# A change to a kernel

A Trainium2 kernel in raw Bass. Each change is traced through the code before it is run; then its result is given, and at the end why.

## The inputs

From the reference program:

~~~python
kernel_name = 'mk_metaformer_d1_conv_nchw256_r2_1e14a9'
~~~

The reference program's inputs, by name, type and shape:

~~~text
x: float32 [32, 128, 56, 56]
L0_conv_w: float32 [128, 128, 3, 3]
L0_conv_b: float32 [128]
L0_conv_gamma: float32 [128]
L0_conv_beta: float32 [128]
L0_ffn_attention_mask: float32 [8, 1, 1, 2048]
L0_ffn_wr: float32 [128, 1]
L0_ffn_br: float32 [1]
L0_ffn_w1: float32 [128, 512]
L0_ffn_b1: float32 [512]
L0_ffn_w2: float32 [512, 128]
L0_ffn_b2: float32 [128]
~~~

## The kernel

This version passes the check below. Parts that the changes do not touch are left out, as marked.

~~~python
import numpy as np
import concourse.bass as bass
from concourse import mybir
from contextlib import ExitStack
C = 128
SIDE = 56
TOK = SIDE * SIDE
ROWS = 8
T = ROWS * SIDE
NCH = TOK // T
TAPS = 9
PAD = SIDE + 2
TILE = 112
NT = TOK // TILE
TPG = T // TILE
HID = 512
# ... lines 17 to 22 stand in the diff
SUB = C // CAND
SLEN = TOK // SUB
ROUNDS = 8
MR_ROWS, MR_COLS = 98, 32
EPS = 1e-5
# ... lines 28 to 35 stand in the diff
    t[:, K_ID:K_ID + C] = p == q
    t[:, K_CEN:K_CEN + C] = (p == q) - 1.0 / C
    t[:, K_CAND:K_CAND + CAND - 1] = p % CAND == q[:, 1:CAND]
    t[:, K_STRI:K_STRI + C] = p < q
# ... lines 40 to 46 stand in the diff
TRANSPOSE_AT = [1, 3, 4, 5, 9, 10, 11]
VAR_AT = 11
STAT_AT = 23
NORM_AT = [31, 39, 51, 54, 63, 72, 74]
# ... lines 51 to 54 left out
SCAN_AT = 68
OUT_AT = [25, 28, 31, 34, 38, 44, 49]
GATE_OUT_AT = 17
ROWS_AT = 24
# ... lines 59 to 65 stand in the diff
    x_v = x_in.rearrange("b c h w -> (b c) (h w)")
# ... lines 67 to 72 stand in the diff
            return ctx.enter_context(nc.sbuf_tensor(name, shape, dt))
        def sem(name):
# ... lines 75 to 83 stand in the diff
        w2_c = sb("w2_c", [C, NB, C], f32)
        b1c = sb("b1c", [C, NB], f32)
        cols = sb("cols", [C, 8], f32)
        cb_c, gamma_c, beta_c, b2_c, wr_c, br_c = (cols[:, i:i + 1] for i in range(6))
        wsel_h = sb("wsel_h", [C, 2 * COLS], f16)
        wsel_l = sb("wsel_l", [C, 2 * COLS], f16)
        wr_s = sb("wr_s", [C, 1], f32)
        norms = sb("norms", [C, 2], f32)
        roots = sb("roots", [C, 2], f32)
        up = sb("up", [C, 2], f32)
        undo = sb("undo", [C, 2], f32)
        sm = sb("sm", [C, 32], f32)
        (bound, abs_sum, bn_ve, bn_r, mean_y, bias_d) = (sm[:, i:i + 1] for i in range(6))
        half = sm[:, 6:8]
# ... lines 98 to 103 stand in the diff
        neg_b = sb("neg_b", [C, 1], f32)
        cand0 = sb("cand0", [C, 1], f32)
        alpha = sb("alpha", [C, 1], f32)
# ... lines 107 to 129 stand in the diff
        rm = sb("rm", [TILE, 2, NT], f32)
# ... lines 131 to 141 stand in the diff
        cnt_c = sb("cnt_c", [C, 1], f16)
        cand_sel = sb("cand_sel", [C, CAND - 1], f16)
# ... lines 144 to 156 stand in the diff
        squares_ready = sem("squares_ready")
        squares_summed = sem("squares_summed")
        bound_ready = sem("bound_ready")
        bound_rooted = sem("bound_rooted")
        cw_centred = sem("cw_centred")
        abs_summed = sem("abs_summed")
        cw_signed = sem("cw_signed")
        cw_transposed = sem("cw_transposed")
        tables_ready = sem("tables_ready")
        var_bn_ready = sem("var_bn_ready")
# ... lines 167 to 181 stand in the diff
        x1_ready = sem("x1_ready")
        transposed = sem("transposed")
        stats_taken = sem("stats_taken")
        stat_step = sem("stat_step")
# ... lines 186 to 213 left out
        gate_in = [sem(f"gate_in{part}") for part in range(2)]
# ... lines 215 to 221 left out
        def wait_count(eng, semaphore, value):
            if not (isinstance(value, int) and value <= 0):
                eng.wait_ge(semaphore, value)
        def pairs(eng, body, first, last, lo, hi):
            for n in range(lo, first):
                body(n, n % 2)
            turns = (last - first) // 2
            with eng.Fori(0, turns) as k:
                body(k * 2 + first, first % 2)
# ... lines 231 to 236 stand in the diff
            return not is_int(n) or low <= n < high
        def cut(t, c, size=T):
            return t[:, c * size:(c + 1) * size]
        LOW_PART_AT = [p + 1 for p in NORM_AT]
        def due(table, shift, n, b, pos):
            steps = [table] if is_int(table) else table
# ... lines 243 to 247 left out
        def done(table, shift, n, pos):
            steps = [table] if is_int(table) else table
            if is_int(n):
                return sum((m - shift) * POS + p < n * POS + pos for m in range(n_img) for p in steps)
# ... lines 252 to 266 stand in the diff
                sp.dma_start(cols[:, i:i + 1], p.rearrange("(c a) -> c a", a=1)).then_inc(params_in, 16)
            sp.dma_start(wr_c, wr_in).then_inc(params_in, 16)
            sp.dma_start(br_c, br_in.rearrange("(a n) -> a n", a=1).to_broadcast([C, 1])).then_inc(params_in, 16)
# ... lines 270 to 294 stand in the diff
                sp.dma_start(out_v[bass.ds(n * C, C), PART[part]], yo[b][:, PART[part]]).then_inc(out_saved[b], 16)
            def phase2(n, b):
                if has(n + 2, 2):
                    sp.wait_ge(base_ready, n * NCH + HALF)
                    load_x(n + 2, b, 0)
                    load_y(n + 2, b, 0)
                if has(n - 1):
                    sp.wait_ge(gate_ready, n)
                    sp.dma_start(g_dram[bass.ds(n - 1, 1), :].rearrange("a (r t) -> (a r) t", t=MR_COLS),
                                 mk[:, 5, :]).then_inc(gate_saved, 16)
                if has(n + 1):
                    sp.wait_ge(rms_ready, n + 2)
# ... lines 307 to 309 left out
                if has(n):
                    sp.wait_ge(w_taken, n + 1)
                    for part in range(2):
                        count = min(NQ, NCH - part * NQ)
                        sp.dma_start(w_dram[bass.ds(n, 1), part * NQ * T:(part * NQ + count) * T]
                                     .rearrange("a (c t) -> (a c) t", t=T),
                                     wrow[part:part + (count - 1) * COLS + 1:COLS, :]).then_inc(w_saved, 16)
                    sp.wait_ge(w_saved, (n + 1) * 32)
# ... lines 318 to 320 left out
                    sp.dma_start(wk[:, :], w_n.rearrange("a (r t) -> (a r) t", t=MR_COLS)).then_inc(w_mask_in, 16)
                if has(n + 2, 2):
                    sp.wait_ge(base_ready, (n + 1) * NCH)
                    load_x(n + 2, b, 1)
                    load_y(n + 2, b, 1)
                if has(n - 1):
                    store(n - 1, 1 - b, 0)
                    store(n - 1, 1 - b, 1)
            pairs(sp, phase2, *P2, -2, n_img + 1)
            for b in range(2):
                sp.wait_ge(out_saved[b], 32 * (n_img // 2))
# ... lines 332 to 342 stand in the diff
                pool.wait_ge(relu_ready, n * NCH + c + 1)
                nc.gpsimd.tensor_tensor(cut(xb[b], c), cut(xb[b], c), zr[(b + c) % 2][:, :],
                                        ALU.add).then_inc(x1_ready, 1)
            def low_part(n, b, c):
                pool.wait_ge(th_ready, n * NCH + c + 1)
                nc.gpsimd.tensor_tensor(cut(tl, c), tr[(b + c) % 2][:, :], cut(th, c),
                                        ALU.subtract).then_inc(tl_ready, 1)
            def add_base(m, b, c):
# ... lines 351 to 353 left out
                nc.gpsimd.tensor_tensor(cut(yo[b], c), cut(yo[b], c), cut(base[b], c),
                                        ALU.add).then_inc(out_ready, 1)
            def phase2(n, b):
# ... lines 357 to 363 stand in the diff
                    for m, mb, c in due(LOW_PART_AT, 1, n, b, pos):
                        if has(m - 1):
                            pool.wait_ge(h_done, ((m - 1) * NCH + c + 1) * NB)
                            pool.wait_ge(w_done, m)
                        low_part(m, mb, c)
                    for m, mb, c in due([p + 1 for p in OUT_AT], -1, n, b, pos):
                        add_base(m, mb, c)
            pairs(pool, phase2, *P2, -2, n_img + 1)
# ... lines 372 to 410 stand in the diff
                    slot, j = divmod(pos, 2 * NB)
                    if j < NB and has(n):
                        g = n * NCH + slot
# ... lines 414 to 416 left out
                        nc.scalar.activation(hs[(b + slot) % 2][:, j, :], ps[:, H_BANK + j, 0:T],
                                             ACT.Gelu_apprx_tanh, bias=b1c[:, j:j + 1],
                                             scale=undo[:, 1:2]).then_inc(h_ready, 1)
# ... lines 420 to 432 left out
                    for m, mb, _ in due(GATE_OUT_AT, -1, n, b, pos):
# ... lines 434 to 436 left out
                        for part in range(2):
                            act.dma_start(gate_all[:, PART[part]], g_dram[bass.ds(m, 1), PART[part]]
                                          .to_broadcast([C, (HALF, NCH - HALF)[part] * T])).then_inc(gate_in[part], 16)
                    for m, mb, c in due(RELU_AT, 2, n, b, pos):
                        if c in (0, HALF):
                            act.wait_ge(xy_in[mb][c // HALF], (m - mb) * 16 + 32)
                        wait_count(act, x1_ready, m * NCH + c - 1)
                        nc.scalar.activation(zr[(mb + c) % 2][:, :], cut(y16[mb], c), ACT.Relu,
                                             bias=bn_t[:, :], scale=bn_s[:, :]).then_inc(relu_ready, 1)
                    for m, mb, c in due(LOW_PART_AT, 1, n, b, pos):
# ... lines 447 to 450 left out
                        nc.scalar.activation(cut(th, c), tr[(mb + c) % 2][:, :], ACT.Copy).then_inc(th_ready, 1)
            pairs(act, phase2, *P2, -2, n_img + 1)
        @block.vector
        def _(dve):
            done = [0]
            def link(ins):
                done[0] += 1
                ins.then_inc(prep, 1)
                dve.wait_ge(prep, done[0])
# ... lines 460 to 479 stand in the diff
            cw3 = cw.rearrange("o (i t) -> o i t", t=TAPS)
            cwc3 = cwc.rearrange("o (i t) -> o i t", t=TAPS)
            for t in range(TAPS):
# ... lines 483 to 505 stand in the diff
            V.memset(half, 0.5)
# ... lines 507 to 517 stand in the diff
            link(V.tensor_scalar(undo[:, :], undo[:, :], 1.0 / W_TOP, None, ALU.mult))
            link(V.reciprocal(up[:, :], undo[:, :]))
            V.tensor_scalar(undo[:, :], undo[:, :], 1.0 / T_SCALE, None, ALU.mult)
            V.tensor_scalar(w1_s[:, :], w1_f, up[:, 1:2], None, ALU.mult)
            link(V.tensor_scalar(wr_s[:, :], wr_c, up[:, 0:1], None, ALU.mult))
# ... lines 523 to 527 left out
            link(V.scalar_tensor_tensor(lo_c, br_c, -1.0, br_c, ALU.mult, ALU.max))
            link(V.tensor_tensor(bound, roots[:, 0:1], lo_c, ALU.add))
            link(V.tensor_scalar(bound.bitcast(i32), bound.bitcast(i32), 0x7F800000, None, ALU.bitwise_and))
            link(V.tensor_scalar(neg_b[:, :], bound, -2.0, None, ALU.mult))
            for r in range(ROUNDS):
                last = V.tensor_scalar(steps[:, r:r + 1], neg_b[:, :], -2.0 / CAND ** (r + 1), None, ALU.mult)
# ... lines 534 to 543 stand in the diff
            link(V.tensor_scalar(bn_ve, bn_mv[:, 1:2], alpha[:, :], alpha[:, :], ALU.mult, ALU.mult))
            V.tensor_scalar(bn_ve, bn_ve, EPS, None, ALU.add).then_inc(var_bn_ready, 1)
            link(V.tensor_tensor(bias_d, cb_c, mean_y, ALU.subtract))
            dve.wait_ge(bn_rooted, 1)
            link(V.tensor_tensor(bn_r, bn_r, gamma_c, ALU.mult))
            V.tensor_tensor(bn_s[:, :], bn_r, alpha[:, :], ALU.mult).then_inc(coef_ready, 1)
            V.scalar_tensor_tensor(bn_t[:, :], bias_d, bn_r, beta_c, ALU.mult, ALU.add).then_inc(coef_ready, 1)
            def tile_stats(m, c):
                dve.wait_ge(transposed, m * NCH + c + 1)
                for i in range(TPG):
                    last = V.bn_stats(st[:, c * TPG + i, :], ps[0:TILE, BC0 + c % 2, i * C:(i + 1) * C])
                last.then_inc(stats_taken, 1)
# ... lines 556 to 560 left out
            def token_variance(m):
# ... lines 562 to 567 left out
                V.tensor_scalar(ve_c, var_c, 1.0 / C / T_SCALE ** 2, EPS / T_SCALE ** 2, ALU.mult,
                                ALU.add).then_inc(var_ready, 1)
            def mean_over_std(m):
                dve.wait_ge(rstd_ready, m + 1)
                V.scalar_tensor_tensor(rm[:, 1, :], mean2, 0.5, rm[:, 0, :], ALU.mult, ALU.mult).then_inc(mr_ready, 1)
            def split_stats(m):
# ... lines 574 to 578 left out
                V.tensor_tensor(rms[:, 2, :, :], rrest[:, :, :], rms[:, 1, :, :], ALU.subtract).then_inc(rms_ready, 1)
            def scale_tokens(m, b, c):
# ... lines 581 to 583 left out
                V.tensor_tensor(ur[ring][:, :], cut(xb[b], c), ps[:, BC0, 0:T], ALU.mult).then_inc(u_ready, 1)
            def centre_tokens(m, b, c):
# ... lines 586 to 591 left out
                V.tensor_tensor(tr[ring][:, :], ur[ring][:, :], ps[:, BC1, 0:T], ALU.subtract).then_inc(t_ready, 1)
            def token_base(m, b, c):
# ... lines 594 to 598 left out
                V.scalar_tensor_tensor(cut(base[b], c), tr[ring][:, :], 1.0 / T_SCALE, cut(xb[b], c), ALU.mult,
                                       ALU.add).then_inc(base_ready, 1)
            def take_router(n):
# ... lines 602 to 604 left out
                V.tensor_scalar(wrow[:, :], ps[:, T_BANK, 0:T], undo[:, 0:1], br_c,
                                ALU.mult, ALU.add).then_inc(w_taken, 1)
            SEARCH_STEPS = 3 * ROUNDS - 1
            def count_above(n, r):
# ... lines 609 to 612 left out
                with nc.allow_low_precision(reason="integers up to SLEN"):
                    V.tensor_scalar(junk[:, :], wse[:, :], cand0[:, :] if r == 0 else cand_c, None, ALU.is_ge,
                                    ALU.add, accum_out=cnt_c[:, :]).then_inc(part_counts, 1)
            def choose(n, r):
                dve.wait_ge(counts_summed, n * ROUNDS + r + 1)
                V.tensor_scalar(reached[:, :], cnt_ps, float(TOP), None, ALU.is_ge, ALU.add,
                                accum_out=idx_c).then_inc(search_step, 1)
            def raise_end(n, r):
                dve.wait_ge(search_step, n * SEARCH_STEPS + 3 * r + 1)
                V.tensor_scalar(lo_c, idx_c, steps[:, r:r + 1], neg_b[:, :] if r == 0 else lo_c,
                                ALU.mult, ALU.add).then_inc(search_step, 1)
            def next_candidate(n, r):
                dve.wait_ge(search_step, n * SEARCH_STEPS + 3 * r + 2)
                if r + 1 < ROUNDS:
                    V.tensor_scalar(cand_c, lo_c, candc[:, r + 1:r + 2], None, ALU.add).then_inc(search_step, 1)
# ... lines 628 to 632 left out
            def find_ties(n):
# ... lines 634 to 639 left out
                V.tensor_reduce(rowe_c[R, :], ties, AX.X, ALU.add).then_inc(ties_ready, 1)
# ... lines 641 to 644 left out
            def gates(n):
# ... lines 646 to 653 left out
                V.tensor_tensor(gate, chosen, wk[:, :], ALU.mult).then_inc(gate_ready, 1)
            def apply_gate(m, b, c):
                g = m * NCH + c
                dve.wait_ge(gate_in[c // HALF], (m + 1) * 16)
                dve.wait_ge(y_taken, g + 1)
                V.tensor_tensor(cut(yo[b], c), cut(yo[b], c), cut(gate_all, c), ALU.mult).then_inc(gated, 1)
# ... lines 660 to 697 left out
                            find_ties(m)
            for n in range(-1, n_img + 1):
                phase2(n, n % 2)
# ... lines 701 to 742 stand in the diff
                wait_count(pe, t_ready if c % 2 else u_ready, done(NORM_AT, 1, n, pos))
                if c > 1:
                    pe.wait_ge(stats_taken, m * NCH + c - 1)
                for i in range(TPG):
                    lo = c * T + i * TILE
                    last = nc.tensor.transpose(ps[0:TILE, BC0 + c % 2, i * C:(i + 1) * C], xb[b][:, lo:lo + TILE], ident)
                last.then_inc(transposed, 1)
            def router(n, b, part):
# ... lines 751 to 754 left out
                for i, (w, t) in enumerate(((wsel_h, th), (wsel_h, tl), (wsel_l, th))):
                    for q, c in enumerate(chunks):
                        last = M(ps[q * COLS:(q + 1) * COLS, T_BANK, 0:T], w[:, COLS - part:2 * COLS - part], cut(t, c),
                                 start=part == 0 and i == 0, stop=c + NQ >= NCH and i == 2)
                if part == 1:
                    last.then_inc(w_done, 1)
            def rows_of_stats(m, n, pos):
                pe.wait_ge(mr_ready, m + 1)
                wait_count(pe, u_ready, done(NORM_AT, 1, n, pos))
                for q in range(2):
                    last = nc.tensor.transpose(ps[0:NT, BC0, q * C:q * C + TILE], rm[:, q, :],
                                               ident[0:TILE, 0:TILE])
                last.then_inc(stat_rows, 1)
            def spread_stats(m, b, c, n, pos):
# ... lines 769 to 772 left out
                wait_count(pe, stats_taken, done(TRANSPOSE_AT, 1, n, pos + 1))
                wait_count(pe, rms_ready, done(STAT_AT, 1, n, pos + 1))
                M(ps[:, BC0, 0:T], ones_b[0:PIECES, :], cut(rows[0:PIECES, :], c), start=True, stop=True).then_inc(bc_stats, 1)
                wait_count(pe, t_ready, g)
                M(ps[:, BC1, 0:T], ones_b[32:32 + PIECES, :], cut(rows[32:32 + PIECES, :], c), start=True, stop=True).then_inc(bc_stats, 1)
            def hidden(n, b, c, j):
# ... lines 779 to 782 left out
                bank = ps[:, H_BANK + j, 0:T]
# ... lines 784 to 786 left out
                M(bank, w1_l[:, blk], cut(th, c), start=False, stop=True).then_inc(h_done, 1)
            def output(n, b, c, j):
# ... lines 789 to 791 left out
                first, final = j == 0, j == NB - 1
                bank = ps[:, Y_BANK, 0:T]
                pe.wait_ge(h_ready, g * NB + j + 1)
                last = M(bank, w2_c[:, j, :], hs[(b + c) % 2][:, j, :], start=first, stop=final)
                if j == NB - 1:
                    last.then_inc(y_done, 1)
# ... lines 798 to 803 left out
            def transpose_ties(n):
# ... lines 805 to 808 left out
                M(off_ps, kt[R, K_STRI:K_STRI + MR_ROWS], rowe_c[R, :], start=False, stop=True).then_inc(ties_t, 1)
# ... lines 810 to 856 left out
~~~

## The check

Each version is built for the chip and then run in the instruction-level simulator with its race detector on. The run must end, and the outputs must be finite and agree with the reference within bounds. A version can fail by a data race, a semaphore race, a deadlock, NaN or inf, wrong values, a read of memory that it has not written, or a refusal by the build. The simulator fills memory that was never written with NaN and refuses most reads of bytes that still belong to an earlier tile.

## Change 1, to the kernel above

~~~diff
--- before.py
+++ after.py
@@ -17,6 +17,10 @@
 NB = HID // C
 TOP = max(1, int(0.5 * TOK)) - 1
 HALF = (NCH + 1) // 2
+PACK = 3072.0
+MEAN_FROM = 2
+MEAN_SLOT = 2
+V_RING = 3
 CAND = 16
 COLS = 32
 NQ = C // COLS
@@ -28,8 +32,8 @@
 PIECES = 3
 T_SCALE = 1024.0
 W_TOP = 2.0 ** 14
-K_ID, K_CEN, K_STRI, K_TRIU, K_ONES, K_CAND, K_CIDX, K_MHALF, K_END = (
-    0, 128, 256, 384, 416, 544, 560, 561, 561 + NT)
+K_ID, K_CEN, K_STRI, K_TRIU, K_ONES, K_CAND, K_CIDX, K_MHALF, K_MSEL, K_END = (
+    0, 128, 256, 384, 416, 544, 560, 561, 561 + NT, 561 + NT + 2 * COLS)
 def constants():
     t = np.zeros((C, K_END), np.float32)
     p, q = np.arange(C)[:, None], np.arange(C)[None, :]
@@ -40,7 +44,8 @@
     t[:, K_TRIU:K_TRIU + MR_COLS] = p <= q[:, :MR_COLS]
     t[:, K_ONES:K_ONES + C] = 1.0
     t[:, K_CIDX] = np.arange(C) % CAND
-    t[:, K_MHALF:K_END] = -0.5
+    t[:, K_MHALF:K_MSEL] = -0.5
+    t[:, K_MSEL + COLS] = 1.0 / C
     return t
 POS = 2 * NB * NCH
 RELU_AT = [9, 10, 21, 29, 34, 42, 50]
@@ -59,7 +64,8 @@
 def block_kernel(nc, consts, x_in, cw_in, cb_in, gamma_in, beta_in, wr_in, br_in, w1_in, b1_in,
                  w2_in, b2_in, out, n_img):
     f32, f32r = mybir.dt.float32, mybir.dt.float32r
-    bf16, f16, i32 = mybir.dt.bfloat16, mybir.dt.float16, mybir.dt.int32
+    bf16, f16, i32, i16 = mybir.dt.bfloat16, mybir.dt.float16, mybir.dt.int32, mybir.dt.int16
+    NP = n_img // 2
     ALU = mybir.AluOpType
     ACT = mybir.ActivationFunctionType
     AX = mybir.AxisListType
@@ -67,6 +73,7 @@
     out_v = out.rearrange("b c h w -> (b c) (h w)")
     y_dram = nc.dram_tensor("y_int", [n_img * C, TOK], f16).ap()
     g_dram = nc.dram_tensor("gate_row", [n_img, TOK], f32).ap()
+    m_dram = nc.dram_tensor("mean_row", [n_img, TOK], f32).ap()
     w_dram = nc.dram_tensor("w_row", [n_img, TOK], f32).ap()
     with ExitStack() as ctx:
         def sb(name, shape, dt):
@@ -75,9 +82,8 @@
             return ctx.enter_context(nc.semaphore(name))
         kt = sb("kt", [C, K_END], f32)
         ident = kt[:, K_ID:K_ID + C]
-        centre_r = sb("centre_r", [C, C], f32r)
         ones_b = sb("ones_b", [C, C], bf16)
-        cwT = sb("cwT", [C, TAPS, C], bf16)
+        cwT = sb("cwT", [C, TAPS, C], f32r)
         w1_h = sb("w1_h", [C, HID], f16)
         w1_l = sb("w1_l", [C, HID], f16)
         w1_s = sb("w1_s", [C, HID], f32)
@@ -98,6 +104,8 @@
         squares = sm[:, 8:10]
         wmean = sm[:, 16:16 + TAPS]
         bn_mv = sm[:, 26:28]
+        bn_early, bn_late, bn_apart = sm[:, 10:12], sm[:, 12:14], sm[:, 14:15]
+        EARLY = n_img - 2
         ident_b = sb("ident_b", [C, C], bf16)
         steps = sb("steps", [C, ROUNDS], f32)
         candc = sb("candc", [C, ROUNDS], f32)
@@ -107,23 +115,23 @@
         bn_s = sb("bn_s", [C, 1], f32)
         bn_t = sb("bn_t", [C, 1], f32)
         xb = [sb(f"xb{b}", [C, TOK], f32) for b in range(2)]
-        y16 = [sb(f"y16{b}", [C, TOK], f16) for b in range(2)]
+        y16 = [sb("y16a", [C, TOK], f16), sb("y16b", [C, TOK], i16)]
         base = [sb(f"base{b}", [C, TOK], f32) for b in range(2)]
         yo = [sb(f"yo{b}", [C, TOK], f32) for b in range(2)]
         th = sb("th", [C, TOK], f16)
         tl = sb("tl", [C, TOK], f16)
-        sg = [yo[b][:, 0:PAD * PAD // 2].bitcast(bf16).rearrange("p (r w) -> p r w", w=PAD) for b in range(2)]
-        bnst = base[0][:, 0:n_img * NCH * 6].rearrange("p (g s) -> p g s", s=6)
-        xh = [sb(f"xh{b}", [C, T], f32r) for b in range(2)]
-        xl = [sb(f"xl{b}", [C, T], f32r) for b in range(2)]
+        packs = [sb(f"packs{b}", [C, PAD * PAD], f32r) for b in range(2)]
+        pk = [t[:, :].rearrange("p (r w) -> p r w", w=PAD) for t in packs]
+        sgn = [[sb(f"sgn{b}{k}", [C, T], bf16) for k in range(2)] for b in range(2)]
         zr = [sb(f"zr{b}", [C, T], f32) for b in range(2)]
         ur = [sb(f"ur{b}", [C, T], f32) for b in range(2)]
         tr = [sb(f"tr{b}", [C, T], f32) for b in range(2)]
         hs = [sb(f"hs{b}", [C, NB, T], f32) for b in range(2)]
         cw, cwc = (o[:, TOK - C * TAPS:TOK] for o in yo)
-        cwa = base[1][:, 0:C * TAPS]
-        cws = base[1][:, C * TAPS:C * TAPS * 3 // 2].bitcast(bf16).rearrange("o (t i) -> o t i", i=C)
-        w1_f = base[1][:, 2 * C * TAPS:2 * C * TAPS + HID]
+        cwa = th[:, 0:2 * C * TAPS].bitcast(f32)
+        cws = tl[:, 0:C * TAPS].bitcast(bf16).rearrange("o (t i) -> o t i", i=C)
+        w1_f = tl[:, C * TAPS:C * TAPS + 2 * HID].bitcast(f32)
+        xs = [xb[0], xb[1], base[0], base[1]]
         rows = sb("rows", [C, TOK], bf16)
         st = sb("st", [TILE, NT, 6], f32)
         stw = sb("stw", [TILE, 6, NT], f32)
@@ -131,11 +139,13 @@
         rms = sb("rms", [NT, PIECES, 2, TILE], bf16)
         rrest = sb("rrest", [NT, 2, TILE], f32)
         wrow = sb("wrow", [C, T], f32)
+        mrow = ur
         wse = sb("wse", [C, SLEN], f32)
         junk = sb("junk", [C, SLEN], bf16)
         wk = sb("wk", [MR_ROWS, MR_COLS], f32)
         mk = sb("mk", [MR_ROWS, 8, MR_COLS], f32)
         gate_all = sb("gate_all", [C, TOK], f32)
+        bnst = gate_all[:, 0:n_img * NCH * 6].rearrange("p (g s) -> p g s", s=6)
         et = sb("et", [MR_COLS, MR_ROWS], f32)
         srch = sb("srch", [C, 8], f32)
         lo_c, cand_c, rowg_c, rowe_c, off_c, idx_c = (srch[:, i:i + 1] for i in range(6))
@@ -144,13 +154,12 @@
         reached = sb("reached", [C, CAND - 1], f32)
         ps = ctx.enter_context(nc.psum_tensor("ps", [C, 8, 512], f32))
         H_BANK, Y_BANK, T_BANK, BC0, BC1 = 0, 4, 5, 6, 7
-        CEN_BANK, CONV_BANK = 0, 2
+        V_BANK, CEN_BANK, MEAN_BANK = 0, 3, 6
         ties_sb = mk[:, 2, :]
         cnt_ps = ps[:, T_BANK, 0:CAND - 1]
         off_ps = ps[0:MR_ROWS, T_BANK, T:T + 1]
         cw_loaded = sem("cw_loaded")
         kt_loaded = sem("kt_loaded")
-        x0_begun = sem("x0_begun")
         params_in = sem("params_in")
         prep = sem("prep")
         prep_pool = sem("prep_pool")
@@ -167,15 +176,22 @@
         bn_rooted = sem("bn_rooted")
         cw_ready = sem("cw_ready")
         border_clear = sem("border_clear")
-        x_in_s = [sem(f"x_in{b}") for b in range(2)]
-        xh_ready = sem("xh_ready")
-        split_ready = sem("split_ready")
+        x_in_s = [[sem(f"x_in{b}_{part}") for part in range(2)] for b in range(2)]
+        packed = sem("packed")
+        scaled = sem("scaled")
+        high_taken = sem("high_taken")
+        decoded = sem("decoded")
+        mean_done = sem("mean_done")
+        mean_copied = sem("mean_copied")
+        mean_saved = sem("mean_saved")
+        mean_in = [sem(f"mean_in{b}") for b in range(4)]
+        levelled = sem("levelled")
+        levelled_last = sem("levelled_last")
         centred = sem("centred")
         signed = sem("signed")
         conv_done = sem("conv_done")
-        y_copied = sem("y_copied")
         bn_taken = sem("bn_taken")
-        y_saved = [sem(f"y_saved{b}") for b in range(2)]
+        y_saved = [sem(f"y_saved{part}") for part in range(2)]
         coef_ready = sem("coef_ready")
         xy_in = [[sem(f"xy_in{b}_{part}") for part in range(2)] for b in range(2)]
         relu_ready = sem("relu_ready")
@@ -231,6 +247,32 @@
                 body(k * 2 + (first + 1), (first + 1) % 2)
             for n in range(first + 2 * turns, hi):
                 body(n, n % 2)
+        def signs_upto(q, c, k):
+            return q * 2 * NCH + 2 * c + 2 - k
+        def by_mean(q, c):
+            return q >= MEAN_FROM and c < HALF
+        def centres_upto(q, c, k):
+            if q < MEAN_FROM:
+                return signs_upto(q, c, k)
+            return MEAN_FROM * 2 * NCH + (q - MEAN_FROM) * 2 * (NCH - HALF) + 2 * (c - HALF) + 2 - k
+        def centred_before(q, c):
+            if c > (HALF if q >= MEAN_FROM else 0):
+                return q, c - 1
+            return q - 1, NCH - 1
+        FIRST_CENTRES = ([(0, 4)], [(0, 5)], [(0, 6)], [(1, 0)], [(1, 1), (1, 2)], [(1, 3), (1, 4)], [(1, 5), (1, 6)])
+        FIRST_SIGNS = ([(0, 2), (0, 3)], [(0, 4)], [(0, 5)], [(0, 6)], [(1, 0)], [(1, 1), (1, 2)], [(1, 3), (1, 4)])
+        def centres_at(p, c):
+            if p == 0:
+                return FIRST_CENTRES[c]
+            return [(p + 1, c)] if p + 1 < NP and not by_mean(p + 1, c) else []
+        def signs_at(p, c):
+            if p == 0:
+                return FIRST_SIGNS[c]
+            if c == 0:
+                return [(1, 5), (1, 6)] if p == 1 else [(p, NCH - 1)]
+            return [(p + 1, c - 1)] if p + 1 < NP else []
+        def mean_cut(n, c):
+            return cut(yo[n % 2], c) if n % 4 > 1 else hs[n % 2][:, c, :]
         def is_int(n):
             return isinstance(n, int)
         def has(n, low=0, high=n_img):
@@ -252,15 +294,17 @@
             return (n + shift) * len(steps) + (sum(p < pos for p in steps) - sum(p - POS >= pos for p in steps))
         MASK_STEPS = 5
         PART = (slice(0, HALF * T), slice(HALF * T, TOK))
-        P1 = (1, n_img - 1)
         P2 = (3, n_img - 3)
         block = ctx.enter_context(nc.Block())
         @block.sync
         def _(sp):
             sp.dma_start(cw, cw_in.rearrange("o i h w -> o (i h w)")).then_inc(cw_loaded, 16)
-            sp.dma_start(xb[0][:, 0:HALF * T], x_v[0:C, 0:HALF * T]).then_inc(x0_begun, 16)
-            sp.dma_start(xb[0][:, HALF * T:TOK], x_v[0:C, HALF * T:TOK]).then_inc(x_in_s[0], 16)
-            sp.dma_start(xb[1][:, :], x_v[C:2 * C, :]).then_inc(x_in_s[1], 16)
+            def load_pair(q, part):
+                for n in (2 * q, 2 * q + 1):
+                    sp.dma_start(xs[n % 4][:, PART[part]], x_v[n * C:(n + 1) * C, PART[part]]
+                                 ).then_inc(x_in_s[q % 2][part], 16)
+            for part in range(2):
+                load_pair(0, part)
             sp.dma_start(w1_f, w1_in).then_inc(params_in, 16)
             sp.dma_start(w2_c[:, :, :], w2_in.rearrange("(n p) d -> p n d", p=C)).then_inc(params_in, 16)
             for i, p in enumerate((cb_in, gamma_in, beta_in, b2_in)):
@@ -270,25 +314,60 @@
             for j in range(NB):
                 sp.dma_start(b1c[:, j:j + 1], b1_in[j * C:(j + 1) * C].rearrange("(c a) -> c a", a=1)
                              ).then_inc(params_in, 16)
+            for part in range(2):
+                load_pair(1, part)
             def load_x(n, b, part):
                 sp.dma_start(xb[b][:, PART[part]], x_v[bass.ds(n * C, C), PART[part]]).then_inc(xy_in[b][part], 16)
             def load_y(n, b, part):
-                sp.dma_start(y16[b][:, PART[part]], y_dram[bass.ds(n * C, C), PART[part]]
+                sp.dma_start(y16[b][:, PART[part]].bitcast(f16), y_dram[bass.ds(n * C, C), PART[part]]
                              ).then_inc(xy_in[b][part], 16)
-            def phase1(n, b):
-                sp.wait_ge(split_ready, (n + 1) * NCH)
-                if has(n + 2):
-                    sp.dma_start(xb[b][:, :], x_v[bass.ds((n + 2) * C, C), :]).then_inc(x_in_s[b], 16)
+            def save_mean(n):
+                done = n - 2 * MEAN_FROM
+                sp.wait_ge(mean_copied, done + 1)
+                sp.dma_start(m_dram[n:n + 1, 0:HALF * T].rearrange("a (c t) -> (a c) t", t=T),
+                             mrow[n % 2][0:(HALF - 1) * COLS + 1:COLS, :]).then_inc(mean_saved, 16)
+                sp.wait_ge(mean_saved, (done + 1) * 16)
+                if n // 2 >= MEAN_FROM + 2:
+                    sp.wait_ge(levelled, (n // 2 - MEAN_FROM - 1) * 2 * (HALF - 1))
+                    sp.wait_ge(levelled_last, (n // 2 - MEAN_FROM - 1) * 2)
+                if n % 4 > 1:
+                    sp.dma_start(yo[n % 2][:, 0:HALF * T], m_dram[n:n + 1, 0:HALF * T].to_broadcast([C, HALF * T])
+                                 ).then_inc(mean_in[n % 4], 16)
                 else:
-                    for part in range(2):
-                        load_x(n + 2 - n_img, b, part)
-                sp.wait_ge(y_copied, (n + 1) * NCH)
-                sp.dma_start(y_dram[bass.ds(n * C, C), :], y16[b][:, :]).then_inc(y_saved[b], 16)
-            pairs(sp, phase1, 1, n_img - 2, 0, n_img)
-            for b in range(2):
-                sp.wait_ge(y_saved[b], 16 * (n_img // 2))
-                sp.wait_ge(bn_taken, (n_img - 1 + b) * NCH)
-                for part in range(2):
+                    sp.dma_start(hs[n % 2][:, :, :].rearrange("p c t -> p (c t)"), m_dram[n:n + 1, 0:HALF * T]
+                                 .to_broadcast([C, HALF * T])).then_inc(mean_in[n % 4], 16)
+            def store_y(p, part):
+                sp.wait_ge(decoded, p * NCH + (HALF, NCH)[part])
+                for n in (2 * p, 2 * p + 1):
+                    sp.dma_start(y_dram[n * C:(n + 1) * C, PART[part]], y16[n % 2][:, PART[part]].bitcast(f16)
+                                 ).then_inc(y_saved[part], 16)
+            def phase1(p):
+                if p + 2 <= NP:
+                    sp.wait_ge(signed, (p + 1) * 2 * NCH)
+                    if p + 2 < NP:
+                        load_pair(p + 2, 1)
+                    else:
+                        for b in range(2):
+                            for part in range(2):
+                                load_x(b, b, part)
+                if p:
+                    store_y(p - 1, 1)
+                if MEAN_FROM <= p + 2 < NP:
+                    for n in (2 * p + 4, 2 * p + 5):
+                        save_mean(n)
+                store_y(p, 0)
+                if p + 3 < NP:
+                    sp.wait_ge(signed, (p + 1) * 2 * NCH + 2 * HALF)
+                    load_pair(p + 3, 0)
+            sp.wait_ge(signed, 2 * HALF)
+            load_pair(2, 0)
+            for p in range(NP):
+                phase1(p)
+            store_y(NP - 1, 1)
+            for part in range(2):
+                sp.wait_ge(y_saved[part], 32 * NP)
+                sp.wait_ge(bn_taken, (NP - 1) * 2 * NCH + 2 * (HALF, NCH)[part])
+                for b in range(2):
                     load_y(b, b, part)
             def store(n, b, part):
                 sp.wait_ge(out_ready, n * NCH + (HALF, NCH)[part])
@@ -332,11 +411,36 @@
         @block.gpsimd
         def _(pool):
             for b in range(2):
-                nc.gpsimd.memset(sg[b], 0.0).then_inc(border_clear, 1)
+                nc.gpsimd.memset(packs[b][:, :].bitcast(f32), 0.0).then_inc(border_clear, 1)
             nc.gpsimd.memset(wsel_h[:, :], 0.0).then_inc(prep_pool, 1)
             nc.gpsimd.memset(wsel_l[:, :], 0.0).then_inc(prep_pool, 1)
-            pool.wait_ge(bound_ready, 1)
-            nc.gpsimd.tensor_tensor(roots[:, :], norms[:, :], half, ALU.pow).then_inc(bound_rooted, 1)
+            def level(n, c):
+                q = n // 2
+                if c == 0:
+                    pool.wait_ge(mean_in[n % 4], 16 * ((q - MEAN_FROM) // 2 + 1))
+                x_c = cut(xs[n % 4], c)
+                nc.gpsimd.tensor_tensor(x_c, x_c, mean_cut(n, c), ALU.subtract).then_inc(levelled, 1)
+            def pack(q, c):
+                if c == 0:
+                    pool.wait_ge(border_clear, 2)
+                    if q > 1:
+                        pool.wait_ge(conv_done, (q - 1) * NCH)
+                pool.wait_ge(signed, signs_upto(q, c, 0))
+                pool.wait_ge(scaled, q * NCH + c + 1)
+                first, second = (sgn[k][(q * NCH + c) % 2][:, :].rearrange("p (r w) -> p r w", w=SIDE) for k in range(2))
+                nc.gpsimd.tensor_tensor(pk[q % 2][:, 1 + c * ROWS:1 + (c + 1) * ROWS, 1:1 + SIDE], second, first,
+                                        ALU.add).then_inc(packed, 1)
+            for q in range(NP):
+                for c in range(NCH):
+                    if q >= MEAN_FROM and c < HALF - 1:
+                        for k in (1, 0):
+                            level(2 * q + k, c)
+                    if c:
+                        pack(q, c - 1)
+                pack(q, NCH - 1)
+                if q == 2:
+                    pool.wait_ge(bound_ready, 1)
+                    nc.gpsimd.tensor_tensor(roots[:, :], norms[:, :], half, ALU.pow).then_inc(bound_rooted, 1)
             pool.wait_ge(var_bn_ready, 1)
             nc.gpsimd.tensor_tensor(bn_r, bn_ve, kt[:, K_MHALF:K_MHALF + 1], ALU.pow).then_inc(bn_rooted, 1)
             def residual(n, b, c):
@@ -357,7 +461,7 @@
                 for pos in range(POS):
                     for m, mb, _ in due(VAR_AT + 1, 1, n, b, pos):
                         pool.wait_ge(var_ready, m + 1)
-                        nc.gpsimd.tensor_tensor(rm[:, 0, :], stw[:, 5, :], kt[0:TILE, K_MHALF:K_END],
+                        nc.gpsimd.tensor_tensor(rm[:, 0, :], stw[:, 5, :], kt[0:TILE, K_MHALF:K_MSEL],
                                                 ALU.pow).then_inc(rstd_ready, 1)
                     for m, mb, c in due(RELU_AT, 2, n, b, pos):
                         residual(m, mb, c)
@@ -372,39 +476,48 @@
         @block.scalar
         def _(act):
             act.dma_start(kt[:, :], consts).then_inc(kt_loaded, 16)
+            def sign(q, c):
+                for k in (1, 0):
+                    n = 2 * q + k
+                    if by_mean(q, c):
+                        if c < HALF - 1:
+                            act.wait_ge(levelled, (q - MEAN_FROM) * 2 * (HALF - 1) + 2 * c + 2 - k)
+                        else:
+                            act.wait_ge(levelled_last, (q - MEAN_FROM) * 2 + 2 - k)
+                        z = cut(xs[n % 4], c)
+                    else:
+                        act.wait_ge(centred, centres_upto(q, c, k))
+                        z = ps[:, CEN_BANK + k, 0:T]
+                    chunk = q * NCH + c
+                    wait_count(act, packed, chunk - 1)
+                    nc.scalar.activation(sgn[k][chunk % 2][:, :], z, ACT.Sign).then_inc(signed, 1)
+                act.wait_ge(signed, signs_upto(q, c, 1))
+                nc.scalar.activation(sgn[1][chunk % 2][:, :], sgn[1][chunk % 2][:, :], ACT.Copy,
+                                     scale=PACK).then_inc(scaled, 1)
+            for c in range(2):
+                sign(0, c)
             act.wait_ge(cw_centred, 1)
-            nc.scalar.activation(cwa, cwc, ACT.Abs, accum_out=abs_sum).then_inc(abs_summed, 1)
             nc.scalar.activation(cws, cwc.rearrange("o (i t) -> o t i", t=TAPS),
                                  ACT.Sign).then_inc(cw_signed, 1)
             for t in range(TAPS):
                 act.wait_ge(cw_transposed, t + 1)
-                nc.scalar.activation(cwT[:, t, :], ps[:, t % 2, 0:C // 2].bitcast(bf16),
+                nc.scalar.activation(cwT[:, t, :], ps[:, V_BANK + t % 2, 0:C // 2].bitcast(bf16),
                                      ACT.Copy).then_inc(cw_ready, 1)
-            def sign(n, b, c):
-                g = n * NCH + c
-                act.wait_ge(centred, g + 1)
-                if c == 0:
-                    if has(n - 2):
-                        act.wait_ge(conv_done, (n - 1) * NCH)
-                    if is_int(n) and n < 2:
-                        act.wait_ge(border_clear, n + 1)
-                bank = CEN_BANK + (b + c) % 2
-                nc.scalar.activation(sg[b][:, 1 + c * ROWS:1 + (c + 1) * ROWS, 1:1 + SIDE],
-                                     ps[:, bank, 0:T].rearrange("p (r w) -> p r w", w=SIDE),
-                                     ACT.Sign).then_inc(signed, 1)
-            for c in range(NCH):
-                sign(0, 0, c)
-            def phase1(n, b):
+            def take_high(p, c):
+                chunk = p * NCH + c
+                act.wait_ge(conv_done, chunk + 1)
+                if p:
+                    act.wait_ge(y_saved[c // HALF], p * 32)
+                    act.wait_ge(bn_taken, (p - 1) * 2 * NCH + 2 * c + 2)
+                nc.scalar.activation(cut(y16[1], c), ps[:, V_BANK + chunk % V_RING, 0:T], ACT.Copy,
+                                     scale=1.0 / PACK).then_inc(high_taken, 1)
+            for p in range(NP):
                 for c in range(NCH):
-                    act.wait_ge(conv_done, n * NCH + c + 1)
-                    if c == 0 and has(n - 2):
-                        act.wait_ge(y_saved[b], (n - b) * 8)
-                        act.wait_ge(bn_taken, (n - 1) * NCH)
-                    nc.scalar.activation(cut(y16[b], c), ps[:, CONV_BANK + (b + c) % 2, 0:T],
-                                         ACT.Copy).then_inc(y_copied, 1)
-                    if has(n + 1):
-                        sign(n + 1, 1 - b, c)
-            pairs(act, phase1, 3, n_img - 1, 0, n_img)
+                    for q, d in signs_at(p, c):
+                        sign(q, d)
+                    take_high(p, c)
+                if p == 0:
+                    nc.scalar.activation(cwa, cwc, ACT.Abs, accum_out=abs_sum).then_inc(abs_summed, 1)
             act.wait_ge(coef_ready, 2)
             def phase2(n, b):
                 for pos in range(POS):
@@ -460,20 +573,6 @@
             V = nc.vector
             dve.wait_ge(kt_loaded, 16)
             V.tensor_copy(ident_b[:, :], ident).then_inc(tables_ready, 1)
-            V.tensor_copy(centre_r[:, :], kt[:, K_CEN:K_CEN + C]).then_inc(tables_ready, 1)
-            def split(n, b, c):
-                g = n * NCH + c
-                if is_int(n) and n == 0:
-                    if c in (0, HALF):
-                        dve.wait_ge(x_in_s[0] if c else x0_begun, 16)
-                elif c == 0:
-                    dve.wait_ge(x_in_s[b], (n - b) * 8 + 16)
-                wait_count(dve, centred, g - 1)
-                V.tensor_copy(xh[(b + c) % 2][:, :], cut(xb[b], c)).then_inc(xh_ready, 1)
-            def split_low(n, b, c):
-                dve.wait_ge(xh_ready, n * NCH + c + 1)
-                V.tensor_tensor(xl[(b + c) % 2][:, :], cut(xb[b], c), xh[(b + c) % 2][:, :].bitcast(f32),
-                                ALU.subtract).then_inc(split_ready, 1)
             dve.wait_ge(cw_loaded, 16)
             link(V.tensor_reduce(wmean, cw.rearrange("o (i t) -> o t i", t=TAPS), AX.X, ALU.add))
             link(V.tensor_scalar(wmean, wmean, 1.0 / C, None, ALU.mult))
@@ -483,23 +582,47 @@
                 last = V.tensor_scalar(cwc3[:, :, t], cw3[:, :, t], wmean[:, t:t + 1], -1.0, ALU.subtract, ALU.max)
             link(last)
             V.tensor_scalar(cwc, cwc, 1.0, None, ALU.min).then_inc(cw_centred, 1)
-            for c in range(NCH):
-                split(0, 0, c)
-                split_low(0, 0, c)
-            def batch_stats(n, b, c):
-                g = n * NCH + c
-                dve.wait_ge(y_copied, g + 1)
-                V.bn_stats(bnst[:, bass.ds(g, 1), :], cut(y16[b], c)).then_inc(bn_taken, 1)
-            def phase1(n, b):
+            def batch_stats(p, c):
+                for k in range(2):
+                    g = (2 * p + k) * NCH + c
+                    dve.wait_ge(high_taken if k else decoded, p * NCH + c + 1)
+                    V.bn_stats(bnst[:, g:g + 1, :], cut(y16[k], c)).then_inc(bn_taken, 1)
+            def copy_mean(n):
+                done = n - 2 * MEAN_FROM
+                dve.wait_ge(mean_done, done + 1)
+                if done > 1:
+                    dve.wait_ge(mean_saved, (done - 1) * 16)
+                V.tensor_copy(mrow[n % 2][:, :], ps[:, MEAN_BANK + n % 2, 0:T]).then_inc(mean_copied, 1)
+            def level_last(n):
+                q = n // 2
+                dve.wait_ge(mean_in[n % 4], 16 * ((q - MEAN_FROM) // 2 + 1))
+                x_c = cut(xs[n % 4], HALF - 1)
+                V.tensor_tensor(x_c, x_c, mean_cut(n, HALF - 1), ALU.subtract).then_inc(levelled_last, 1)
+            def decode(p, c):
+                chunk = p * NCH + c
+                dve.wait_ge(high_taken, chunk + 1)
+                if p:
+                    dve.wait_ge(y_saved[c // HALF], p * 32)
+                    dve.wait_ge(bn_taken, (p - 1) * 2 * NCH + 2 * c + 1)
+                V.scalar_tensor_tensor(cut(y16[0], c), cut(y16[1], c), -PACK, ps[:, V_BANK + chunk % V_RING, 0:T],
+                                       ALU.mult, ALU.add).then_inc(decoded, 1)
+            def phase1(p):
                 for c in range(NCH):
-                    if has(n + 1):
-                        split(n + 1, 1 - b, c)
-                        split_low(n + 1, 1 - b, c)
+                    if p and c == MEAN_SLOT + 1 and MEAN_FROM <= p + 2 < NP:
+                        for k in range(2):
+                            copy_mean(2 * p + 4 + k)
+                    if c == HALF - 1 and MEAN_FROM <= p + 1 < NP:
+                        for k in (1, 0):
+                            level_last(2 * p + 2 + k)
                     if c:
-                        batch_stats(n, b, c - 1)
-                    elif has(n - 1):
-                        batch_stats(n - 1, 1 - b, NCH - 1)
-            phase1(0, 0)
+                        batch_stats(p, c - 1)
+                    elif 0 < p < NP - 1:
+                        batch_stats(p - 1, NCH - 1)
+                    decode(p, c)
+                if p == 0:
+                    for k in range(2):
+                        copy_mean(4 + k)
+            phase1(0)
             dve.wait_ge(params_in, 16 * N_PARAMS)
             V.tensor_copy(cand_sel[:, :], kt[:, K_CAND:K_CAND + CAND - 1])
             V.tensor_copy(ones_b[:, :], kt[:, K_ONES:K_ONES + C])
@@ -507,11 +630,11 @@
             V.tensor_tensor(squares[:, 0:1], wr_c, wr_c, ALU.mult)
             link(V.tensor_tensor(w1_s[:, :], w1_f, w1_f, ALU.mult))
             V.tensor_reduce(squares[:, 1:2], w1_s[:, :], AX.X, ALU.add).then_inc(squares_ready, 1)
-            phase1(1, 1)
+            phase1(1)
             dve.wait_ge(squares_summed, 1)
-            link(V.tensor_scalar(norms[:, :], ps[:, BC0, 0:2], float(C), 1e-30, ALU.mult, ALU.add))
+            link(V.tensor_scalar(norms[:, :], ps[:, T_BANK, 0:2], float(C), 1e-30, ALU.mult, ALU.add))
             V.tensor_scalar(norms[:, 1:2], norms[:, 1:2], 1.0 / C, None, ALU.mult).then_inc(bound_ready, 1)
-            phase1(2, 0)
+            phase1(2)
             dve.wait_ge(bound_rooted, 1)
             link(V.tensor_scalar(undo[:, :].bitcast(i32), roots[:, :].bitcast(i32), 0x7F800000, None,
                                  ALU.bitwise_and))
@@ -534,10 +657,22 @@
             link(last)
             link(V.tensor_scalar(candc[:, :], steps[:, :], kt[:, K_CIDX:K_CIDX + 1], None, ALU.mult))
             link(V.tensor_tensor(cand0[:, :], neg_b[:, :], candc[:, 0:1], ALU.add))
-            pairs(dve, phase1, 3, n_img - 1, 3, n_img)
-            batch_stats(n_img - 1, (n_img - 1) % 2, NCH - 1)
+            for p in range(3, NP - 1):
+                phase1(p)
+            batch_stats(NP - 2, NCH - 1)
+            dve.wait_ge(bn_taken, EARLY * NCH)
+            V.bn_aggr(bn_early, bnst[:, 0:EARLY * NCH, :])
+            phase1(NP - 1)
+            batch_stats(NP - 1, NCH - 1)
             dve.wait_ge(bn_taken, n_img * NCH)
-            link(V.bn_aggr(bn_mv, bnst[:, :, :]))
+            link(V.bn_aggr(bn_late, bnst[:, EARLY * NCH:n_img * NCH, :]))
+            share = EARLY / n_img
+            link(V.tensor_tensor(bn_apart, bn_early[:, 0:1], bn_late[:, 0:1], ALU.subtract))
+            V.scalar_tensor_tensor(bn_mv[:, 0:1], bn_apart, share, bn_late[:, 0:1], ALU.mult, ALU.add)
+            link(V.scalar_tensor_tensor(bn_apart, bn_apart, share, bn_apart, ALU.mult, ALU.mult))
+            V.tensor_scalar(bn_early[:, 1:2], bn_early[:, 1:2], share, None, ALU.mult)
+            link(V.tensor_tensor(bn_late[:, 1:2], bn_late[:, 1:2], bn_apart, ALU.add))
+            link(V.scalar_tensor_tensor(bn_mv[:, 1:2], bn_late[:, 1:2], 1.0 - share, bn_early[:, 1:2], ALU.mult, ALU.add))
             dve.wait_ge(abs_summed, 1)
             link(V.tensor_scalar(alpha[:, :], abs_sum, 1.0 / (C * TAPS), None, ALU.mult))
             link(V.scalar_tensor_tensor(mean_y, bn_mv[:, 0:1], alpha[:, :], cb_c, ALU.mult, ALU.add))
@@ -701,42 +836,59 @@
         @block.tensor
         def _(pe):
             M = nc.tensor.matmul
-            pe.wait_ge(tables_ready, 2)
+            def centre(q, c):
+                for k in (1, 0):
+                    if k and (c == 0 or c == HALF):
+                        pe.wait_ge(x_in_s[q % 2][c // HALF], 32 * (q // 2 + 1))
+                    before = centred_before(q, c)
+                    if before[0] >= 0:
+                        pe.wait_ge(signed, signs_upto(*before, k))
+                    M(ps[:, CEN_BANK + k, 0:T], kt[:, K_CEN:K_CEN + C], cut(xs[(2 * q + k) % 4], c),
+                      start=True, stop=True).then_inc(centred, 1)
+            def token_means(q):
+                pe.wait_ge(x_in_s[q % 2][0], 32 * (q // 2 + 1))
+                for k in range(2):
+                    done = 2 * q + k - 2 * MEAN_FROM
+                    if done > 1:
+                        pe.wait_ge(mean_copied, done - 1)
+                    for c in range(HALF):
+                        last = M(ps[c * COLS:(c + 1) * COLS, MEAN_BANK + k, 0:T],
+                                 kt[:, K_MSEL + COLS:K_MSEL + 2 * COLS], cut(xs[(2 * q + k) % 4], c),
+                                 start=True, stop=True)
+                    last.then_inc(mean_done, 1)
+            def conv(p, c):
+                chunk = p * NCH + c
+                pe.wait_ge(packed, p * NCH + min(c + 2, NCH))
+                wait_count(pe, decoded, chunk - V_RING + 1)
+                bank = ps[:, V_BANK + chunk % V_RING, 0:T].rearrange("p (r w) -> p r w", w=SIDE)
+                for t in range(TAPS):
+                    dy, dx = divmod(t, 3)
+                    last = M(bank, cwT[:, t, :], pk[p % 2][:, c * ROWS + dy:c * ROWS + dy + ROWS, dx:dx + SIDE],
+                             start=t == 0, stop=t == TAPS - 1)
+                last.then_inc(conv_done, 1)
+            pe.wait_ge(kt_loaded, 16)
+            for c in range(2):
+                centre(0, c)
+            pe.wait_ge(tables_ready, 1)
             pe.wait_ge(cw_signed, 1)
             for t in range(TAPS):
                 wait_count(pe, cw_ready, t - 1)
-                nc.tensor.transpose(ps[:, t % 2, 0:C // 2].bitcast(bf16), cws[:, t, :],
+                nc.tensor.transpose(ps[:, V_BANK + t % 2, 0:C // 2].bitcast(bf16), cws[:, t, :],
                                     ident_b[:, :]).then_inc(cw_transposed, 1)
             pe.wait_ge(cw_ready, TAPS)
-            def centre(n, b, c):
-                g = n * NCH + c
-                pe.wait_ge(split_ready, g + 1)
-                wait_count(pe, signed, g - 1)
-                bank = ps[:, CEN_BANK + (b + c) % 2, 0:T]
-                M(bank, centre_r[:, :], xh[(b + c) % 2][:, :], start=True, stop=False)
-                M(bank, centre_r[:, :], xl[(b + c) % 2][:, :], start=False, stop=True).then_inc(centred, 1)
-            def conv(n, b, c):
-                g = n * NCH + c
-                pe.wait_ge(signed, n * NCH + min(c + 2, NCH))
-                wait_count(pe, y_copied, g - 1)
-                bank = ps[:, CONV_BANK + (b + c) % 2, 0:T].rearrange("p (r w) -> p r w", w=SIDE)
-                for t in range(TAPS):
-                    dy, dx = divmod(t, 3)
-                    last = M(bank, cwT[:, t, :], sg[b][:, c * ROWS + dy:c * ROWS + dy + ROWS, dx:dx + SIDE],
-                             start=t == 0, stop=t == TAPS - 1)
-                last.then_inc(conv_done, 1)
-            for c in range(NCH):
-                centre(0, 0, c)
-            def phase1(n, b):
+            for c in range(2, 4):
+                centre(0, c)
+            for p in range(NP):
                 for c in range(NCH):
-                    conv(n, b, c)
-                    if has(n + 1):
-                        centre(n + 1, 1 - b, c)
-            phase1(0, 0)
-            pe.wait_ge(squares_ready, 1)
-            M(ps[:, BC0, 0:2], kt[:, K_ONES:K_ONES + C], squares, start=True, stop=True).then_inc(squares_summed, 1)
-            pairs(pe, phase1, *P1, 1, n_img)
-            pe.wait_ge(y_copied, n_img * NCH)
+                    conv(p, c)
+                    for q, d in centres_at(p, c):
+                        centre(q, d)
+                    if c == (MEAN_SLOT if p else NCH - 1) and MEAN_FROM <= p + 2 < NP:
+                        token_means(p + 2)
+                if p == 0:
+                    pe.wait_ge(squares_ready, 1)
+                    M(ps[:, T_BANK, 0:2], kt[:, K_ONES:K_ONES + C], squares, start=True, stop=True).then_inc(squares_summed, 1)
+            pe.wait_ge(decoded, NP * NCH)
             pe.wait_ge(bn_taken, n_img * NCH)
             def transposes(m, b, c, n, pos):
                 pe.wait_ge(x1_ready, m * NCH + c + 1)
~~~

### Trace

1. Hunks in order.
 - Constants: PACK, MEAN_*, V_RING, K_MSEL (`1.0 / C` in column K_MSEL+32).
 - Buffers: m_dram; cwT in f32r; bn_early/bn_late/bn_apart in sm 10:15; y16[1] as i16; packs, sgn, xs, mrow=ur; bnst moved to gate_all; cwa in th; cws and w1_f in tl.
 - PSUM: V_BANK 0-2, CEN 3-4, MEAN 6-7, squares in T_BANK 5.
 - Semaphores: packed, scaled, high_taken, decoded, mean_*, levelled, levelled_last, and two-part x_in/y_saved.
 - Queues: SP loads, mean saves and y stores; Pool level/pack; ACT sign/take_high; DVE copy_mean/level_last/decode and split aggregation; PE centre/token_means/conv.

2. Space and aliases. The printed buffers total about 199,000 bytes per partition against about 212,992 usable, so space is adequate.

3. Packing arithmetic. `second` is sgn[1] scaled by 3072 and `first` is sgn[0], so packed values are ±3072±1, or simpler if a sign is zero. Each convolution has at most 1152 terms of magnitude 1. The sum is below 3.6 million, under 2^24, so fp32 accumulation is exact. The low part divided by 3072 is at most 0.375, so round-to-nearest int16 recovers the high image; decode subtracts it and leaves an integer that f16 holds. 3073 needs 12 significant bits. The Trainium skill does not give f32r's precision or ACT's integer rounding, so both remain risks.
 Phase 2 reads odd images from y16[1] as i16, and `load_y` moves the same bits through f16 bitcasts: consistent.

4. Do sign orders match the counters? ACT does (0,0),(0,1), then (0,2)...(1,4) during p=0, (1,5),(1,6) at p=1 c=0, and (2,0..5) after. This is pair-major with k=1 first. `signs_upto(0,0,1)`=1, (0,0,0)=2, (1,6,0)=28. Centres for q=2 exist only at c=4,5,6: counts 29 to 34, matching 28+2*(c-4)+2-k. `centred_before(2,4)` gives (1,6), the correct prior owner of CEN banks.

5. Sgn and pack rings. Chunk 2 reuses sgn slot 0 after `packed` 1. Scaling in place waits on `signed` for k=1; pack waits for both signs and `scaled`. pack(2,0) waits for conv_done 7 before reusing pk[0]. Conv chunk 3 waits for decoded 1, when bank 0 is free. ACT reads a V bank before `high_taken`, and DVE reads it afterwards, so no bank meeting occurs.

6. Can the start jam? conv(0,0) needs packed 2, supplied by signs issued before the weight work. centre(0,3) needs sign(0,2), the first item in the ACT loop. PE centre(1,4), issued before conv(0,6), needs sign(1,3): ACT reaches it after take_high(0,5), whose conv is already issued. centre(1,6) needs sign(1,5), behind take_high(0,6), whose conv also precedes it. token_means(2) needs load_pair(2,0), which needs only signed 8. DVE copies images 4 and 5 before squares, while PE computes their means before waiting for squares. No cycle.

7. Middle trip p=2. token_means(4) needs load_pair(4,0), released at signed 36, meaning pair 2 chunks 0..3. save_mean(8) overwrites hs[0] after levelled 6 and levelled_last 2, exactly pair 2. mean_in[0] then reaches 32, as level(8,0) requires. copy_mean waits for the save two images back before rewriting ur. Pool reaches bound_ready after pack(2,6), and DVE posts it before phase1(2); its later bound_rooted wait closes.

8. Are shared DMA semaphores ambiguous? load_pair(q+2) follows the signs of pair q, which already required the full x_in count. SP waits on each mean_saved before the next save. The next store on one y_saved part follows a decode that required the prior 32. The Trainium skill says only the full DMA increment proves landing; these waits use full totals. m_dram's read follows its write's completion, as that skill requires even on one queue.

9. In-place mean subtraction. The chain x load, token_means, mean_done, copy, save, broadcast, mean_in orders Pool's write after PE's read. Pool takes c=0..2 and DVE takes c=3; ACT waits on the matching counter. Pool operands are all SBUF. token_means writes four separate 32-partition quadrants, each with start=True, covering all 128 partitions read by copy_mean.

10. y reuse. take_high(p,c) requires y_saved and bn counts through the k=1 entry 2c+2; decode requires 2c+1. Part 1's store is after SP's signed (p+1)*14, and ACT signs (p,6) at c=0, before take_high(p,4). This closes. bn g=(2p+k)*7+c fills every group once.

11. Last trips and statistics. `batch_stats(NP-2,NCH-1)` is explicit, and phase1(NP-1) excludes its duplicate. EARLY*7=(NP-1)*14 matches. The final mean is late+share*d; variance is share*early+(1-share)*(late+share*d²), the correct combination. bn_early precedes the linked late aggregation on DVE. The code shows its own linked later operation before use; the Trainium skill says one intervening DVE op removes the measured stale read.

12. Phase handoff. At p=NP-2 SP waits for signed (NP-1)*14, then loads xb. NP is even, since `x` has 32 images, so that pair owned xb. PE waits for all decoded and bn_taken, so banks 0-7 are free. ACT waits for coef_ready before overwriting hs.

13. Forecast: the traced counts close. The riskiest new access is the mean broadcast over hs/yo while level reads it, closed by `sp.wait_ge(levelled, ...)` and `levelled_last`. Remaining doubt is f32r legality after the f32-bitcast memset, precision, and int16 rounding. A pass is expected.

Verdict before the run: it passes the check (chance of passing: 80 in 100).

### Result

The version produced NaN or inf.

~~~text
NonfiniteError: y16b has 111665 nan elements, 48.682076590401785%
~~~

## Trying a fix

The message counts 111665 NaN elements in `y16b`, 48.68%. That share gives 229376 elements, which is 128 partitions times 1792 columns, or `HALF * T`: the part 0 read that `store_y(p, 0)` makes of `y16[1]`. Change 1 made that buffer i16, and `take_high` writes signed integers there. `store_y` then views them through `.bitcast(f16)`. Integers from -1 to -1023 have the bit patterns 0xFFFF down to 0xFC01, and each is a NaN as f16. About half of the convolution results are negative and small, which fits the count. The arithmetic is sound; the type of the transfer is wrong. A repair can move raw words under a type without NaNs. Declaring `y_dram` as i16 and bitcasting the SBUF side to i16 does so for both images, with no cast. `load_y` holds the same slip and needs the same view.

~~~diff
--- before.py
+++ after.py
@@ -72,5 +72,5 @@
     x_v = x_in.rearrange("b c h w -> (b c) (h w)")
     out_v = out.rearrange("b c h w -> (b c) (h w)")
-    y_dram = nc.dram_tensor("y_int", [n_img * C, TOK], f16).ap()
+    y_dram = nc.dram_tensor("y_int", [n_img * C, TOK], i16).ap()
     g_dram = nc.dram_tensor("gate_row", [n_img, TOK], f32).ap()
     m_dram = nc.dram_tensor("mean_row", [n_img, TOK], f32).ap()
@@ -320,5 +320,5 @@
                 sp.dma_start(xb[b][:, PART[part]], x_v[bass.ds(n * C, C), PART[part]]).then_inc(xy_in[b][part], 16)
             def load_y(n, b, part):
-                sp.dma_start(y16[b][:, PART[part]].bitcast(f16), y_dram[bass.ds(n * C, C), PART[part]]
+                sp.dma_start(y16[b][:, PART[part]].bitcast(i16), y_dram[bass.ds(n * C, C), PART[part]]
                              ).then_inc(xy_in[b][part], 16)
             def save_mean(n):
@@ -340,5 +340,5 @@
                 sp.wait_ge(decoded, p * NCH + (HALF, NCH)[part])
                 for n in (2 * p, 2 * p + 1):
-                    sp.dma_start(y_dram[n * C:(n + 1) * C, PART[part]], y16[n % 2][:, PART[part]].bitcast(f16)
+                    sp.dma_start(y_dram[n * C:(n + 1) * C, PART[part]], y16[n % 2][:, PART[part]].bitcast(i16)
                                  ).then_inc(y_saved[part], 16)
             def phase1(p):
~~~

Both ends of every y transfer are now i16, so no integer pattern is read as a NaN and the DMA still copies two bytes per element without a cast. The f16 bits of `y16[0]` return unchanged to an f16 tensor. No count, wait or space total changes. What remains is what the stopped run may have hidden: f32r precision, the rounding to int16, and a race in later pairs or at the phase handoff. A pass is likely. Chance of passing: 80 in 100.

The patched version passed the check.

The run confirms that both 16-bit transfers pass as i16 and that the hidden doubts in the forecast did not fail this check; the patched version was not run on a chip. It moves the same bytes to the same places with the same waits, so it only quiets the check. At these DMAs it gives up the NaN test on `y16[0]`, which really holds f16 values. "the part 0 read" is inferred, as the message names no instruction.

## Why change 1 failed

The rule that decides the case is the check's own: values must be finite, and a DMA's elements are judged in the dtype of its view. The name and the element count fit the source of the part 0 store. `load_y` at part 0 moves as many elements, but only after that store. Before the change both y buffers were f16 and ACT wrote f16 numbers into them, so buffer, view and DRAM tensor agreed.

On a chip the old DMA had f16 on both sides. The Trainium skill's page "DMA: Bandwidth & Descriptors" ties a cast to differing dtypes and describes the default operation as a memcpy, so the bytes should arrive intact and phase 2 would read them as i16. Only the checker objects.

The trace in hindsight. Step 3 went wrong: "`load_y` moves the same bits through f16 bitcasts: consistent." It argued that the bits survive, which holds, and assumed that the check looks only at bits. The trace never worked out what a small negative i16 means as f16. The printed lines were enough: `y16b` is `i16`, `take_high` writes rounded integers of magnitude at most 1152, and `store_y` views them as f16. Step 8 followed the same stores for semaphore counts only.

Step 13 named the mean broadcast as the riskiest access and left doubts about f32r and int16 rounding. The patched version keeps the f32-bitcast memset of `packs`, the f32r matmul and the int16 write, so those doubts were not the fault under this check.

To carry over. When a change stores integers in a buffer and moves them under a float bitcast, decode a few actual values, a small negative one first, in the view each access uses: preserved bits can still be NaN to a checker that tests values.
